# A change to a kernel

A Trainium2 kernel in raw Bass. Each change is traced through the code before it is run; then its result is given, and at the end why.

## The inputs

From the reference program:

~~~python
kernel_name = 'mk_prb_d2_jaxref_r4_139f95'
~~~

The reference program's inputs, by name, type and shape:

~~~text
L0_attn_x: float32 [4, 1024, 256]
L0_attn_W_qkv: float32 [256, 768]
L0_attn_b_qkv: float32 [768]
L0_attn_W_out: float32 [256, 256]
L0_attn_b_out: float32 [256]
L0_ffn_Wq: float32 [256, 256]
L0_ffn_routers: float32 [255, 256]
L0_ffn_leaf_keys: float32 [256, 256]
L0_ffn_leaf_values: float32 [256, 256]
L0_ffn_Wout_w: float32 [256, 256]
L0_ffn_Wout_b: float32 [256]
L1_attn_W_kqv: float32 [256, 768]
L1_attn_b_kqv: float32 [768]
L1_attn_W_o: float32 [256, 256]
L1_attn_b_o: float32 [256]
L1_ffn_router_w: float32 [256, 8]
L1_ffn_gate_w: float32 [8, 256, 256]
L1_ffn_up_w: float32 [8, 256, 256]
L1_ffn_down_w: float32 [8, 256, 256]
L1_ffn_shared_gate_w: float32 [256, 512]
L1_ffn_shared_up_w: float32 [256, 512]
L1_ffn_shared_down_w: float32 [512, 256]
~~~

## The kernel

This version passes the check below. Parts that the changes do not touch are left out, as marked.

~~~python
from contextlib import ExitStack
import concourse.bass as bass
from concourse import mybir
F32 = mybir.dt.float32
BF16 = mybir.dt.bfloat16
F32R = mybir.dt.float32r
ACT = mybir.ActivationFunctionType
ALU = mybir.AluOpType
AX = mybir.AxisListType
P = 128
B, T, D = 4, 1024, 256
N = B * T
NT = N // P
TB = T // P
KD = D // P
H, DK = 16, 16
NODE = 255
DEPTH = 8
E, ES = 8, 2
EA = E + ES
FF = 256
C = 512
NC_ = T // C
EPS = 1e-5
SCALE = 1.0 / DK ** 0.5
NEG = -1.0e30
LOWEST = -3.0e38
HP = 7
G4 = 4
NG = H // G4
PAIRS = [(0, 0), (0, 1), (1, 0), (1, 1), (0, 2), (2, 0)]
ROWS = len(PAIRS) * DK
ROWS_M = ROWS + 3
class Steps:
    def __init__(self, eng, sem):
        self.eng, self.sem, self.at, self.n, self.outer = eng, sem, 0, 0, []
    def did(self, instruction):
        instruction.then_inc(self.sem, 1)
        self.n += 1
        self.eng.wait_ge(self.sem, self.at + self.n)
    def enter(self, i, per):
        self.outer.append((self.at, self.n))
        self.at, self.n = self.at + self.n + i * per, 0
    def leave(self, count, per):
        assert self.n == per, (self.n, per)
        self.at, self.n = self.outer.pop()
        self.n += count * per
def spread(main, other):
    merged, k = [], 0
    for i, item in enumerate(main):
        merged.append(item)
        upto = len(other) * (i + 1) // len(main)
        merged += other[k:upto]
        k = upto
    return merged
steps = [(qc, kt) for qc in range(NC_) for kt in range(4 * (qc + 1))]
units = [(hh, i, part) for hh in range(G4) for i in range(TB) for part in range(1 + (i >= 4))]
NS_, NU = len(steps), len(units)
AT = NU // 8
KQ_ORDER = [0, 2, 1, 3]
NV = NC_ * EA
NQ = 2 * NV
def outputs(first, end):
    return [(e, 0, j - lag) for j in range(first, end + 1) for e, lag in (("O1", 0), ("O3", 1), ("O2", 0), ("O4", 1))
            if first <= j - lag < end]
def attention_order():
    order = [("A", 0, u) for u in range(NU)] + [("N", 0, 0), ("NT", 0, 0), ("R", 0, 0)]
    early = outputs(0, TB // 2)
    pending = None
    for g in range(NG):
        order += [("S0", g, 0), ("S1", g, 0)]
        for t in range(NS_):
            found = []
            if g + 1 < NG:
                found = [("A", g + 1, u) for u in range(AT * t, min(NU, AT * t + AT))]
                if AT * t < NU <= AT * t + AT:
                    found.append(("N", g + 1, 0))
            more = t + 1 < NS_
            order += found[0:2] + [("S0", g, t + 1)] * more + found[2:3] + [("S1", g, t + 1)] * more
            order += found[3:4] + [("PV", g, t)] + found[4:]
            if pending:
                order.append(pending)
                pending = None
            if AT * (t - 1) < NU <= AT * t and g + 1 < NG:
                order.append(("NT", g + 1, 0))
            if g + 1 == NG and t >= 5:
                order += early[:3]
                del early[:3]
            if t + 1 == NS_ or steps[t + 1][0] != steps[t][0]:
                order.append(("CE", g, steps[t][0]))
                pending = ("CT", g, steps[t][0])
            if g == 0 and t == 0:
                order.append(("STATS", 0, 0))
            if g == 0 and t == 2:
                order.append(("RT", 0, 0))
    return order + early + [pending] + outputs(TB // 2, TB)
def tile_order():
    order = [(e, 0) for e in ("T0", "T1", "T1L", "T2", "T3")]
    for j in range(TB):
        back, more = j > 0, j + 1 < TB
        for e in ("H0", "K0", "H1", "K0L", "H2", "K1", "T0", "K1A", "H3", "T1", "H4", "H5", "T1L", "H6",
                  "T2", "H7", "H8", "T3", "H9", "H10"):
            if e[0] == "H":
                order.append((e, j))
            elif e[0] == "K" and back:
                order.append((e, j - 1))
            elif e[0] == "T" and more:
                order.append((e, j + 1))
    return order + [(e, TB - 1) for e in ("K0", "K0L", "K1", "K1A")]
def expert_order():
    order = []
    for q in range(NQ + 2):
        for e, lag in (("G", 0), ("X", 1), ("U", 0), ("D", 2), ("M", 0)):
            if 0 <= q - lag < NQ:
                order.append((e, q - lag))
    return order
ATTENTION, TILES, EXPERTS = attention_order(), tile_order(), expert_order()
BOTH = spread(EXPERTS, TILES)
USES = [e for e in TILES if e[0] in ("T1", "T2", "T3", "K0", "K1")]
TILE_USE = {e: n for n, e in enumerate(USES)}
LAST_READ = {"T1": "xlow_ready", "T2": "half_ready", "T3": "tanh_done", "K0": "clow_ready", "K1": "x2_done"}
OWN = [(HP, HP + (H - HP + 1) // 2), (HP + (H - HP + 1) // 2, H)]
SHARE = [(0, 3), (3, 5), (5, HP)]
def output_banks(u):
    if u <= TB // 2:
        return 0, 1, u
    return (0, 3)[u % 2], (1, 4)[u % 2], u - 1
def q_span(qc, kt):
    first = max(qc * C, kt * P)
    return first, (qc + 1) * C - first
def build(nc, x, w_qkv, b_qkv, w_out, b_out0, wq, routersT, leafT, woutT, wout_b, w_kqv, b_kqv, b_kq, w_o,
          b_o, router_w, w_gate, w_up, w_down, out):
    ctx = ExitStack()
    with ctx:
        def sb(name, shape, dt=F32):
            return ctx.enter_context(nc.sbuf_tensor(name, shape, dt))
        xs = sb("xs", [P, NT, D])
        wqkv_r = sb("wqkv_r", [P, 2, KD, 3 * D], F32R)
        rq_r = sb("rq_r", [P, 2, KD, D], F32R)
        wout_r = sb("wout_r", [P, 2, KD, D], F32R)
        lw_r = sb("lw_r", [P, 2, KD, D], F32R)
        wkqv_r = sb("wkqv_r", [P, 2, KD, 3 * D], F32R)
        wo_r = sb("wo_r", [P, 2, KD, D], F32R)
        rw_r = sb("rw_r", [P, 2, KD, E], F32R)
        rw_s = sb("rw_s", [P, KD, E])
        bias_r = sb("bias_r", [2, 6 * D], F32R)
        BQKV, BOUT, BV, BO = 0, 3 * D, 4 * D, 5 * D
        ones_r = sb("ones_r", [2, P], F32R)
        bkq = sb("bkq", [P, 4])
        ident = sb("ident", [P, P])
        identb = sb("identb", [P, P], BF16)
        mask_n = sb("mask_n", [P, P], BF16)
        mask_t = sb("mask_t", [P, P], BF16)
        one = sb("one", [P, 1])
        pause = sb("pause", [P, 1])
        idle = sb("idle", [P, 3])
        half = sb("half", [P, TB])
        st = sb("st", [P, 2 * TB, 6])
        mv = sb("mv", [P, 2 * TB, 2])
        var = sb("var", [P, 2 * TB])
        rstd = sb("rstd", [P, 2 * TB])
        xbT = sb("xbT", [P, 2, KD, T], F32R)
        nmp = sb("nmp", [P, G4, TB, 2])
        nm = sb("nm", [P, TB, G4])
        nmr = sb("nmr", [P, TB, G4])
        nmb = sb("nmb", [P, TB, G4], BF16)
        ns = sb("ns", [P, TB, 3, G4])
        rc = sb("rc", [P, G4, G4])
        LG = sb("LG", [P, TB, E])
        LP = sb("LP", [P, TB, E])
        CMB = sb("CMB", [P, TB, E])
        lmax = sb("lmax", [P, TB])
        lsum = sb("lsum", [P, TB])
        top8 = sb("top8", [P, TB, 8])
        rep8 = sb("rep8", [P, TB, 8])
        xn2 = [sb(f"xn2_{i}", [P, D]) for i in range(2)]
        AREA = 26944
        base = nc.sbuf_base
        arena = sb("arena", [P, AREA])
        free, pieces = [0], []
        def take(shape, dt=F32, rows=P):
            words = 1
            for n in shape:
                words *= n
            if dt == BF16:
                words //= 2
            pieces.append(nc.alloc_sbuf_tensor_at(f"piece{len(pieces)}", [rows, *shape], dt, offset=base + 4 * free[0]))
            free[0] += (words + 7) // 8 * 8
            assert free[0] <= AREA, free[0]
            return pieces[-1][(slice(None),) * (1 + len(shape))]
        parts = take([4, 3, T], BF16)
        QS = [take([G4, T], BF16) for _ in range(2)]
        KS = [take([G4, T], BF16) for _ in range(2)]
        rest_at, free[0] = free[0], 0
        QS.append(take([G4, T], BF16))
        KS.append(take([G4, T], BF16))
        assert free[0] <= 4 * 3 * T // 2
        free[0] = 4 * 3 * T // 2 + G4 * T // 2
        cT = [take([2, KD, P], F32R) for _ in range(2)]
        free[0] = rest_at
        pt_at = free[0]
        PT = [take([G4, C]) for _ in range(2)]
        vaug = take([TB, H, 32])
        ctxN = take([TB, D])
        CA = take([C])
        NR = take([T], BF16, rows=3 * G4)
        cT8 = take([T], rows=E)
        free[0] = pt_at
        XF = [take([C]) for _ in range(2)]
        RR = take([C])
# ... lines 211 to 214 left out
        SG = [take([C]) for _ in range(2)]
        HS = [take([C]) for _ in range(2)]
        HF = [take([C]) for _ in range(2)]
        h_at = free[0]
        HR = [take([2, C], F32R) for _ in range(4)]
        tiles_at = free[0]
        free[0] = h_at
        YT = take([KD, NC_, C])
# ... lines 223 to 247 left out
        PS = ctx.enter_context(nc.psum_tensor("PS", [P, 8, C], F32))
        ACC, TILE = 3, 7
        scr_parts = nc.dram_tensor("scr_parts", (4, P, 3, T), BF16).ap()
        scr_ones = nc.dram_tensor("scr_ones", (3 * G4, T), BF16).ap()
        scr_cmb = nc.dram_tensor("scr_cmb", (EA, T), F32).ap()
        scr_w = nc.dram_tensor("scr_w", (EA, P, 2, KD, 3 * FF), F32).ap()
        s = {name: ctx.enter_context(nc.semaphore(name)) for name in (
# ... lines 255 to 260 left out
            "aug_ready ln_ready lnT_done bhigh_ready blow2_ready kq_done kq_evac parts_ready "
            "parts_stored v_done v_evac lshifted lprobs_ready cmb_ready cmbT_done cmbT_ready "
            "cmb_stored stack0 stack1 stack2 neg0 neg1 neg2 a_scored a_maxed ns_ready nsT_done nr_ready "
            "s_scored p_ready pv_done c_evac ctxT_done cn_done woT_done wohigh_ready wolow_ready "
            "wo_done wo_added "
# ... lines 266 to 271 left out
        def W(eng, name, b, per, c):
            if c > 0:
                eng.wait_ge(s[name] if isinstance(name, str) else name, b * per + c)
        block = ctx.enter_context(nc.Block())
        @block.sync
        def _(sp):
# ... lines 278 to 305 left out
            def attention(b):
                def store_parts(n):
                    W(sp, "parts_ready", b, 8, 4 * n + 4)
                    for blk in KQ_ORDER[2 * n:2 * n + 2]:
                        sp.dma_start(scr_parts[blk], parts[:, blk, :, :]).then_inc(s["parts_stored"], 16)
                def load_stack(g):
                    if g % 2 == 0:
                        W(sp, "parts_stored", b, 64, 32 * (g // 2) + 32)
                    W(sp, "pv_done", b, NG * NS_, NS_ * (g - 2))
                    p0 = (g % 2) * G4 * DK
                    for dst, base, side in ((KS, 0, 1), (QS, 2, 0)):
                        for r, pair in enumerate(PAIRS):
                            src = scr_parts[base + g // 2, p0:p0 + G4 * DK, pair[side], :]
                            sp.dma_start(dst[g % 3][r * DK:(r + 1) * DK, :, :],
                                         src.rearrange("(h d) t -> d h t", d=DK)).then_inc(stack[g % 3], 16)
                    if g < 3:
                        sp.dma_start(KS[g][ROWS:ROWS_M, :, :], scr_ones.rearrange("(p h) t -> p h t", h=G4)).then_inc(stack[g], 16)
                def load_neg(g):
                    W(sp, "nr_ready", b, 2 * NG, 2 * g + 2)
                    for p in range(3):
                        sp.dma_start(QS[g % 3][ROWS + p:ROWS + p + 1, :, :], NR[p * G4:(p + 1) * G4, :]).then_inc(neg[g % 3], 16)
                store_parts(0)
                load_stack(0)
# ... lines 329 to 338 left out
            def load_cb(e, slot):
                src = scr_cmb[bass.ds(e, 1), :].partition_broadcast(P).rearrange("p o t -> p (o t)")
                sp.dma_start(cb[slot], src).then_inc(ec[slot], 16)
            def experts(b):
                W(sp, "pv_done", b, NG * NS_, NG * NS_)
                W(sp, "cmb_stored", b, 16, 16)
                for e in range(2):
                    load_cb(e, e)
                for e in range(2, EA):
                    W(sp, "hf_ready", b, NQ, 4 * (e - 1))
                    load_cb(e, e % 2)
                W(sp, "y_added", b, TB, TB)
                ov = out.rearrange("(b n p) d -> b p n d", p=P, b=B)
                sp.dma_start(ov[bass.ds(b, 1), :, :, :].rearrange("o p n d -> p (o n) d"),
                             xs[:, bass.ds(b * TB, TB), :]).then_inc(s["stored"], 16)
# ... lines 354 to 362 left out
        def _(pool):
            G = nc.gpsimd
# ... lines 365 to 372 left out
            step.did(G.memset(half[:, :], -0.5))
            step.did(G.memset(mask_n[:, :], 0.0))
            step.did(G.memset(mask_t[:, :], 0.0))
            step.did(G.affine_select(out=mask_n[:, :], in_=mask_n[:, :], compare_op=ALU.is_ge, fill=NEG,
                                     base=0, pattern=[[-1, P]], channel_multiplier=1))
            step.did(G.affine_select(out=mask_t[:, :], in_=mask_t[:, :], compare_op=ALU.is_ge, fill=NEG,
                                     base=0, pattern=[[1, P]], channel_multiplier=-1))
            G.tensor_scalar(identb[:, :], ident[:, :], 1.0, None, ALU.mult).then_inc(s["const_done"], 1)
            def power(n, sl):
                pool.wait_ge(s["var_ready"], n)
                lo = sl * TB
                G.tensor_tensor(rstd[:, lo:lo + TB], var[:, lo:lo + TB], half[:, :], ALU.pow).then_inc(s["rstd_ready"], 1)
            def tile(kind, j, bt):
                if kind[0] != "H":
                    return
                h, sl, g = int(kind[1:]), j % 2, gates[j % 2]
                q, k, v = (qkv[sl][:, :, i, :] for i in range(3))
                if h < len(SHARE):
                    a, z = SHARE[h]
                    if h == 0:
                        W(pool, "qkv_ready", bt, TB, j + 1)
                        W(pool, "part_reduced", bt, 2 * TB, 2 * j)
                    i = G.tensor_tensor(prod[:, a:z, :, :], q[:, a:z, :].unsqueeze(2).to_broadcast([P, z - a, H, DK]),
                                        k.unsqueeze(1).to_broadcast([P, z - a, H, DK]), ALU.mult)
                    if h == len(SHARE) - 1:
                        i.then_inc(s["mulp_done"], 1)
                levels = {3: range(0, 5), 4: range(5, 6), 5: range(6, 7), 9: range(7, 8)}.get(h, ())
                for l in levels:
# ... lines 401 to 406 left out
                    if l == DEPTH - 1:
                        W(pool, "backT_done", bt, TB, j - 1)
                    to = leaf[sl] if l == DEPTH - 1 else tree[l].rearrange("p (n c) -> p n c", c=2)
                    step.did(G.tensor_tensor(to[:, :, 1], tree[l - 1], g[:, m - 1:2 * m - 1], ALU.mult))
                    i = G.tensor_tensor(to[:, :, 0], tree[l - 1], to[:, :, 1], ALU.subtract)
                    if l < DEPTH - 1:
                        step.did(i)
                    else:
                        i.then_inc(s["leaf_ready"], 1)
                if 6 <= h < 6 + len(SHARE):
                    a, z = SHARE[h - 6]
                    if h == 6:
                        W(pool, "probs_ready", bt, TB, j + 1)
                        W(pool, "part_reduced", bt, 2 * TB, 2 * j + 1)
                    i = G.tensor_tensor(prod[:, a:z, :, :], prob[:, a:z, :].unsqueeze(2).to_broadcast([P, z - a, DK, H]),
                                        v.rearrange("p g d -> p d g").unsqueeze(1).to_broadcast([P, z - a, DK, H]), ALU.mult)
                    if h - 6 == len(SHARE) - 1:
                        i.then_inc(s["mulp_done"], 1)
            def expert(kind, q, b):
                if kind != "M":
                    return
                v = q // 2
                e, c = divmod(v, 2)
                if q % 4 == 2 and 2 <= e + 1 < EA:
                    W(pool, "y_done", b, NQ, 4 * e)
                    rest(2)
                    load_weights(e + 1)
                if v % 2 == 0 and q % 2 == 0:
                    W(pool, ec[e % 2], b, 16 * 5, 16 * (e // 2 + 1))
                W(pool, "hs_ready", b, NQ, q + 1)
                W(pool, "hlow_ready", b, NQ, q - 1)
                G.tensor_tensor(HF[q % 2], HS[q % 2], cb[e % 2][:, c * C:(c + 1) * C], ALU.mult).then_inc(s["hf_ready"], 1)
            def rest(i):
                G.tensor_tensor(idle[:, i:i + 1], one[:, :], one[:, :], ALU.mult)
            def load_weights(e):
                G.dma_start(ww[e % 2], scr_w[e]).then_inc(ew[e % 2], 16)
            def both(b, events):
                for kind, n in events:
                    if kind[0] in "THK":
                        tile(kind, n, b + 1)
                    else:
                        expert(kind, n, b)
            def start(b):
                W(pool, "ln_ready", b, TB, 1)
                rest(0)
                G.memset(vaug[:, :, :, DK:32], 1.0).then_inc(s["aug_ready"], 1)
                W(pool, "pv_done", b, NG * NS_, 3 * NS_)
                rest(1)
                for e in range(2):
                    load_weights(e)
# ... lines 457 to 475 left out
        def _(dve):
            V = nc.vector
            step = Steps(dve, s["d_step"])
            def low(to, whole, high):
                return V.tensor_tensor(to, whole, high.bitcast(F32), ALU.subtract)
            def norm_stats(tile0, sl, first=0):
                lo = sl * TB
                V.memset(pause[:, :], 0.0)
                for j in range(first, TB):
                    i = V.bn_stats(st[:, lo + j, :], xs[:, tile0 + j, :])
                step.did(i)
                V.memset(pause[:, :], 0.0)
                for j in range(TB):
                    i = V.bn_aggr(mv[:, lo + j, :], st[:, lo + j, :])
                step.did(i)
                V.tensor_scalar(var[:, lo:lo + TB], mv[:, lo:lo + TB, 1], EPS, None, ALU.add).then_inc(s["var_ready"], 1)
            V.memset(nmp[:, :, :, :], LOWEST)
            V.memset(rep8[:, :, :], -1.0)
            dve.wait_ge(s["x_loaded"], 16)
# ... lines 495 to 505 left out
            def tile(kind, j, bt):
                sl = j % 2
                q, k, v = (qkv[sl][:, :, i, :] for i in range(3))
                def scores(a, z):
                    return V.tensor_tensor(prod[:, a:z, :, :], q[:, a:z, :].unsqueeze(2).to_broadcast([P, z - a, H, DK]),
                                           k.unsqueeze(1).to_broadcast([P, z - a, H, DK]), ALU.mult)
                def values(a, z):
                    return V.tensor_tensor(prod[:, a:z, :, :], prob[:, a:z, :].unsqueeze(2).to_broadcast([P, z - a, DK, H]),
                                           v.rearrange("p g d -> p d g").unsqueeze(1).to_broadcast([P, z - a, DK, H]), ALU.mult)
                def summed(a, z):
                    return V.tensor_reduce(att[:, a:z, :], prod[:, a:z, :, :], AX.X, ALU.add)
                if kind == "T0":
                    W(dve, "xT_done", bt, TB, j - 1)
# ... lines 519 to 533 left out
                elif kind in ("H4", "H10"):
                    n = 2 * j + 1 + (kind == "H10")
                    W(dve, "mulp_done", bt, 2 * TB, n)
                    summed(0, HP).then_inc(s["part_reduced"], 1)
                    W(dve, "part_reduced", bt, 2 * TB, n)
                    if kind == "H10":
                        W(dve, "backT_done", bt, TB, j - 1)
                        V.tensor_tensor(ctx0[sl], att, mx.unsqueeze(2).to_broadcast([P, H, DK]), ALU.mult).then_inc(s["ctx_ready"], 1)
                elif kind == "H5":
                    step.did(V.tensor_reduce(mx, att, AX.X, ALU.max))
                    V.tensor_tensor(att, att, mx.unsqueeze(2).to_broadcast([P, H, H]), ALU.subtract).then_inc(s["shifted"], 1)
                elif kind == "H6":
                    W(dve, "probs_ready", bt, TB, j + 1)
                    step.did(V.tensor_reduce(sums, prob, AX.X, ALU.add))
                    V.reciprocal(mx, sums)
                    if j > 0:
                        V.bn_stats(st[:, TB + j - 1, :], xs[:, bt * TB + (j - 1), :])
                    step.did(values(*OWN[0]))
                elif kind == "H7":
                    step.did(values(*OWN[1]))
                elif kind == "H8":
                    summed(*OWN[0])
                elif kind == "H9":
                    summed(*OWN[1])
                elif kind == "K0L":
                    W(dve, "chigh_ready", bt, TB, j + 1)
                    i = low(clT[sl][:, 1, :, :], PS[:, TILE, :].rearrange("p (k t) -> p k t", k=4), clT[sl][:, 0, :, :])
                    i.then_inc(s["clow_ready"], 1)
                elif kind == "K1A":
                    W(dve, "out_done", bt, TB, j + 1)
                    V.tensor_tensor(xs[:, bt * TB + j, :], PS[:, TILE, 0:D], xs[:, bt * TB + j, :], ALU.add).then_inc(s["x2_done"], 1)
            def expert(kind, q, b):
                if kind == "M":
                    W(dve, "silu_done", b, NQ, q + 1)
                    W(dve, "gu_done", b, 2 * NQ, 2 * q + 2)
                    W(dve, "hf_ready", b, NQ, q - 1)
                    V.tensor_tensor(HS[q % 2], SG[q % 2], PS[:, (2 * q + 1) % 3, :], ALU.mult).then_inc(s["hs_ready"], 1)
                elif kind == "X":
                    W(dve, "hhigh_ready", b, NQ, q + 1)
                    low(HR[q % 4][:, 1, :], HF[q % 2], HR[q % 4][:, 0, :]).then_inc(s["hlow_ready"], 1)
            def both(b, events):
                for kind, n in events:
                    if kind[0] in "THK":
                        tile(kind, n, b + 1)
                    else:
                        expert(kind, n, b)
                for j in range(TB):
                    W(dve, "yT_done", b, TB, j + 1)
                    V.tensor_tensor(xs[:, b * TB + j, :], PS[:, j % 2, 0:D], xs[:, b * TB + j, :], ALU.add).then_inc(s["y_added"], 1)
            def attention(b, more):
                dve.wait_ge(s["x2_done"], b * TB + TB)
                norm_stats(b * TB, 1, TB - 1)
                dve.wait_ge(s["rstd_ready"], b * 2 + 2)
                for j in range(TB):
                    W(dve, "lnT_done", b, TB, j - 1)
                    V.tensor_scalar(xn2[j % 2][:, :], xs[:, b * TB + j, :], mv[:, TB + j, 0:1], rstd[:, TB + j:TB + j + 1],
                                    ALU.subtract, ALU.mult).then_inc(s["ln_ready"], 1)
                    if j >= 1:
                        low_xb(b, j - 1)
                low_xb(b, TB - 1)
                for u in range(8):
                    blk, c = KQ_ORDER[u // 2], u % 2
                    to = [parts[:, blk, p, c * C:(c + 1) * C] for p in range(3)]
                    W(dve, "kq_evac", b, 8, u + 1)
                    step.did(V.tensor_copy(to[0], XF[u % 2]))
                    step.did(V.tensor_tensor(RR, XF[u % 2], to[0], ALU.subtract))
                    step.did(V.tensor_copy(to[1], RR))
                    V.tensor_tensor(to[2], RR, to[1], ALU.subtract).then_inc(s["parts_ready"], 1)
                    if u < 7:
                        W(dve, "parts_ready", b, 8, u + 1)
                for kind, g, u in ATTENTION:
                    if kind == "A":
                        hh, i, part = units[u]
                        w = min(C, (i + 1) * P - part * C)
                        W(dve, "a_scored", b, NG * NU, g * NU + u + 1)
                        V.tensor_reduce(nmp[:, hh, i, part:part + 1], PS[:, u % 2, 0:w], AX.X, ALU.max).then_inc(s["a_maxed"], 1)
                    elif kind == "N":
                        W(dve, "a_maxed", b, NG * NU, (g + 1) * NU)
                        W(dve, "nsT_done", b, 2 * NG, 2 * g)
                        step.did(V.tensor_reduce(nm[:, :, :].rearrange("p i h -> p h i"), nmp[:, :, :, :], AX.X, ALU.max))
                        step.did(V.tensor_scalar(nm[:, :, :], nm[:, :, :], -1.0, None, ALU.mult))
                        step.did(V.tensor_copy(nmb[:, :, :], nm[:, :, :]))
                        V.tensor_copy(ns[:, :, 0, :], nmb[:, :, :])
                        step.did(V.tensor_tensor(nmr[:, :, :], nm[:, :, :], nmb[:, :, :], ALU.subtract))
                        step.did(V.tensor_copy(nmb[:, :, :], nmr[:, :, :]))
                        V.tensor_copy(ns[:, :, 1, :], nmb[:, :, :])
                        V.tensor_tensor(ns[:, :, 2, :], nmr[:, :, :], nmb[:, :, :], ALU.subtract).then_inc(s["ns_ready"], 1)
                    elif kind == "STATS":
                        if more:
                            norm_stats((b + 1) * TB, 0)
                    elif kind == "R":
                        W(dve, "v_evac", b, TB, TB)
                        step.did(V.tensor_reduce(lmax[:, :], LG[:, :, :], AX.X, ALU.max))
                        V.tensor_tensor(LP[:, :, :], LG[:, :, :], lmax[:, :].unsqueeze(2).to_broadcast([P, TB, E]),
                                        ALU.subtract).then_inc(s["lshifted"], 1)
                        W(dve, "lprobs_ready", b, 1, 1)
                        step.did(V.tensor_reduce(lsum[:, :], LP[:, :, :], AX.X, ALU.add))
                        step.did(V.reciprocal(lmax[:, :], lsum[:, :]))
                        step.did(V.tensor_tensor(LP[:, :, :], LP[:, :, :], lmax[:, :].unsqueeze(2).to_broadcast([P, TB, E]), ALU.mult))
                        V.memset(pause[:, :], 0.0)
                        for j in range(TB):
                            i = V.max(top8[:, j, :], LP[:, j, :])
                        step.did(i)
                        step.did(V.tensor_copy(rep8[:, :, 0:2], top8[:, :, 0:2]))
                        V.memset(pause[:, :], 0.0)
                        for j in range(TB):
                            i = V.match_replace(out=CMB[:, j, :], in_to_replace=rep8[:, j, :], in_values=LP[:, j, :], imm_value=0.0)
                        step.did(i)
                        V.tensor_tensor(CMB[:, :, :], LP[:, :, :], CMB[:, :, :], ALU.subtract).then_inc(s["cmb_ready"], 1)
                    elif kind == "CT":
                        k = 2 * g + u
                        W(dve, "ctxT_done", b, 2 * NG, k + 1)
                        got = PS[:, 2, :].rearrange("p (q h e) -> p q h e", q=4, h=G4)
                        step.did(V.reciprocal(rc[:, :, :], got[:, :, :, DK]))
                        V.tensor_tensor(ctxN[:, 4 * u:4 * u + 4, g * G4 * DK:(g + 1) * G4 * DK].rearrange("p q (h d) -> p q h d", d=DK),
                                        got[:, :, :, 0:DK], rc[:, :, :].unsqueeze(3).to_broadcast([P, 4, G4, DK]),
                                        ALU.mult).then_inc(s["cn_done"], 1)
                    elif kind == "O2":
                        W(dve, "wohigh_ready", b, TB, u + 1)
                        low(cT[u % 2][:, 1, :, :], PS[:, output_banks(u)[0], 0:D].rearrange("p (k t) -> p k t", k=KD),
                            cT[u % 2][:, 0, :, :]).then_inc(s["wolow_ready"], 1)
                    elif kind == "O4":
                        W(dve, "wo_done", b, TB, u + 1)
                        V.tensor_tensor(xs[:, b * TB + u, :], PS[:, output_banks(u)[1], 0:D], xs[:, b * TB + u, :], ALU.add).then_inc(s["wo_added"], 1)
            def low_xb(b, j):
                W(dve, "bhigh_ready", b, TB, j + 1)
                t = slice(j * P, (j + 1) * P)
                low(xbT[:, 1, :, t], PS[:, 4 + j % 2, 0:D].rearrange("p (k t) -> p k t", k=KD), xbT[:, 0, :, t]).then_inc(s["blow2_ready"], 1)
            dve.wait_ge(s["rstd_ready"], 1)
            marks = [i for i, e in enumerate(TILES) if e[0] in ("H1", "H8")][:EA]
            for i, (kind, j) in enumerate(TILES):
                tile(kind, j, 0)
                if i in marks:
                    e = marks.index(i)
                    dve.wait_ge(s["ehigh_done"], e + 1)
                    low(ehl[e % 2][:, 1, :, :], eraw[e % 2], ehl[e % 2][:, 0, :, :]).then_inc(s["elow_done"], 1)
            dve.wait_ge(s["others_loaded"], 16 * (B - 1))
            for slot in range(2):
                dve.wait_ge(e_stored[slot], 16 * (EA // 2))
            per = 4 + 8 * 3 + NG * 5 + 7 + 2 * NG + 6 * TB
            with dve.Fori(0, B - 1) as b:
                step.enter(b, per)
                attention(b, True)
                dve.wait_ge(s["rstd_ready"], b * 2 + 3)
                both(b, BOTH)
                step.leave(B - 1, per)
            attention(B - 1, False)
            both(B - 1, EXPERTS)
        @block.scalar
        def _(act):
            A = nc.scalar
# ... lines 685 to 712 left out
            def expert(kind, q, b):
                if kind == "G":
                    W(act, "gu_done", b, 2 * NQ, 2 * q + 1)
                    W(act, "hs_ready", b, NQ, q - 1)
                    A.activation(SG[q % 2], PS[:, (2 * q) % 3, :], ACT.Silu).then_inc(s["silu_done"], 1)
                elif kind == "X":
                    W(act, "hf_ready", b, NQ, q + 1)
                    W(act, "y_done", b, NQ, q - 3)
                    A.copy(HR[q % 4][:, 0, :], HF[q % 2]).then_inc(s["hhigh_ready"], 1)
            def both(b, events):
                for kind, n in events:
                    if kind[0] in "THK":
                        tile(kind, n, b + 1)
                    else:
                        expert(kind, n, b)
                W(act, "y_done", b, NQ, NQ)
                A.copy(YT[:, 0, :, :], PS[:, ACC:ACC + 2, :])
                A.copy(YT[:, 1, :, :], PS[:, ACC + 2:ACC + 4, :]).then_inc(s["y_evac"], 1)
            def attention(b):
# ... lines 732 to 739 left out
                for j in range(TB):
# ... lines 741 to 743 left out
                    A.copy(vaug[:, j, :, 0:DK], PS[:, 4 + j % 2, 0:D].rearrange("p (h d) -> p h d", d=DK))
                    A.copy(LG[:, j, :], PS[:, 4 + j % 2, D:D + E]).then_inc(s["v_evac"], 1)
                for kind, g, u in ATTENTION:
                    if kind == "NT":
                        for c in range(2):
                            W(act, "nsT_done", b, 2 * NG, 2 * g + c + 1)
                            if c == 0 and g > 0:
                                W(act, neg[g - 1], b, 48 * (1 + (g == 1)), 48)
                            A.copy(NR[:, c * C:(c + 1) * C], PS[0:3 * G4, 2, :]).then_inc(s["nr_ready"], 1)
# ... lines 753 to 766 left out
                    elif kind == "CE":
                        k = 2 * g + u
                        W(act, "pv_done", b, NG * NS_, g * NS_ + (4 if u == 0 else NS_))
                        W(act, "ctxT_done", b, 2 * NG, k)
                        A.copy(CA, PS[:, 7, :]).then_inc(s["c_evac"], 1)
# ... lines 772 to 800 left out
        def _(pe):
            M = nc.tensor
            def three(to, left, right, start, stop=True, blocks=range(KD)):
                passes = [(k, a, z) for k in blocks for a, z in ((0, 0), (0, 1), (1, 0))]
                for n, (k, a, z) in enumerate(passes):
                    last = M.matmul(to, left(a, k), right(z, k), start=start and n == 0, stop=stop and n + 1 == len(passes))
                return last
            def bias(to, at, n):
                M.matmul(to, ones_r[:, :], bias_r[:, at:at + n], start=True, stop=False)
            pe.wait_ge(s["folds_loaded"], 64)
            for bank, left, right in ((0, wq_s, rT_s), (2, lT_s, wwT_s)):
                for m in range(KD):
                    for k in range(KD):
                        last = M.matmul(PS[:, bank + m, 0:D], left[:, k, m * P:(m + 1) * P], right[:, k, :], start=k == 0, stop=k == KD - 1)
            last.then_inc(s["fold_done"], 1)
            pe.wait_ge(s["const_done"], 1)
            pe.wait_ge(s["consts_ready"], 1)
# ... lines 818 to 820 left out
            def tile(kind, j, bt):
# ... lines 822 to 827 left out
                if kind == "T1":
                    W(pe, "xn_ready", bt, TB, j + 1)
                    for k in range(KD):
                        last = M.transpose(PS[:, TILE, k * P:(k + 1) * P], xn[sl][:, k * P:(k + 1) * P], ident[:, :])
                    last.then_inc(s["xT_done"], 1)
                elif kind in ("T2", "T3"):
                    left = lambda a, k: xnT[sl][:, a, k, :]
                    if kind == "T2":
                        W(pe, "xlow_ready", bt, TB, j + 1)
                        bias(PS[:, TILE, :], BQKV, C)
                        three(PS[:, TILE, :], left, lambda z, k: wqkv_r[:, z, k, 0:C], False).then_inc(s["proj1_done"], 1)
                    else:
                        bias(PS[:, TILE, 0:D], BQKV + C, D)
                        three(PS[:, TILE, 0:D], left, lambda z, k: wqkv_r[:, z, k, C:3 * D], False)
                        three(PS[:, TILE, D:2 * D], left, lambda z, k: rq_r[:, z, k, :], True).then_inc(s["proj2_done"], 1)
                elif kind == "K0":
                    W(pe, "leaf_ready", bt, TB, j + 1)
                    W(pe, "ctx_ready", bt, TB, j + 1)
                    c, lf = ctx0[sl].rearrange("p h d -> p (h d)"), leaf[sl].rearrange("p n c -> p (n c)")
                    for k in range(4):
                        a = (c, lf)[k // 2]
                        last = M.transpose(PS[:, TILE, k * P:(k + 1) * P], a[:, k % 2 * P:(k % 2 + 1) * P], ident[:, :])
                    last.then_inc(s["backT_done"], 1)
                elif kind == "K1":
                    W(pe, "clow_ready", bt, TB, j + 1)
                    to = PS[:, TILE, 0:D]
                    bias(to, BOUT, D)
                    three(to, lambda a, k: clT[sl][:, a, k, :], lambda z, k: wout_r[:, z, k, :], False, stop=False)
                    three(to, lambda a, k: clT[sl][:, a, 2 + k, :], lambda z, k: lw_r[:, z, k, :], False).then_inc(s["out_done"], 1)
            def expert(kind, q, b):
                v, f = divmod(q, 2)
                e, c = divmod(v, 2)
                if kind in ("G", "U"):
                    n = 2 * q + (kind == "U")
                    if kind == "G" and q == 4 * e:
                        W(pe, ew[e % 2], b, 16 * 5, 16 * (e // 2 + 1))
                    if n >= 3:
                        W(pe, "hs_ready" if (n - 3) % 2 else "silu_done", b, NQ, (n - 3) // 2 + 1)
                    o = (n % 2) * FF + f * P
                    three(PS[:, n % 3, :], lambda a, k: ww[e % 2][:, a, k, o:o + P], lambda z, k: xbT[:, z, k, c * C:(c + 1) * C],
                          True).then_inc(s["gu_done"], 1)
                elif kind == "D":
                    W(pe, "hlow_ready", b, NQ, q + 1)
                    for m in range(KD):
                        last = three(PS[:, ACC + 2 * m + c, :], lambda a, k: ww[e % 2][:, a, k, 2 * FF + m * P:2 * FF + (m + 1) * P],
                                     lambda z, k: HR[q % 4][:, z, :], e == 0 and f == 0, stop=e == EA - 1 and f == 1, blocks=[f])
                    last.then_inc(s["y_done"], 1)
            def both(b, events):
                for kind, n in events:
                    if kind[0] in "THK":
                        tile(kind, n, b + 1)
                    else:
                        expert(kind, n, b)
                W(pe, "y_evac", b, 1, 1)
                for j in range(TB):
                    W(pe, "y_added", b, TB, j - 1)
                    for m in range(KD):
                        last = M.transpose(PS[:, j % 2, m * P:(m + 1) * P], YT[:, m, j // 4, (j % 4) * P:(j % 4 + 1) * P], ident[:, :])
                    last.then_inc(s["yT_done"], 1)
            def attention(b):
                for j in range(TB):
                    W(pe, "ln_ready", b, TB, j + 1)
                    W(pe, "blow2_ready", b, TB, j - 1)
                    for k in range(KD):
                        last = M.transpose(PS[:, 4 + j % 2, k * P:(k + 1) * P], xn2[j % 2][:, k * P:(k + 1) * P], ident[:, :])
                    last.then_inc(s["lnT_done"], 1)
                for u in range(8):
                    m, c = KQ_ORDER[u // 2], u % 2
                    if u == 0:
                        W(pe, "blow2_ready", b, TB, TB)
                    W(pe, "kq_evac", b, 8, u - 3)
                    three(PS[:, u % 4, :], lambda a, k: wkqv_r[:, a, k, m * P:(m + 1) * P], lambda z, k: xbT[:, z, k, c * C:(c + 1) * C],
                          True).then_inc(s["kq_done"], 1)
                for j in range(TB):
                    W(pe, "v_evac", b, TB, j - 1)
                    left = lambda a, k: xbT[:, a, k, j * P:(j + 1) * P]
                    to = PS[:, 4 + j % 2, 0:D]
                    bias(to, BV, D)
                    three(to, left, lambda z, k: wkqv_r[:, z, k, 2 * D:3 * D], False)
                    three(PS[:, 4 + j % 2, D:D + E], left, lambda z, k: rw_r[:, z, k, :], True).then_inc(s["v_done"], 1)
                W(pe, "kq_evac", b, 8, 8)
                for kind, g, u in ATTENTION:
                    Q, K = QS[g % 3], KS[g % 3]
                    if kind == "A":
                        hh, i, part = units[u]
                        w = min(C, (i + 1) * P - part * C)
                        if u == 0:
                            n = 16 * 2 * len(PAIRS)
                            W(pe, stack[g % 3], b, n + 16 + n * (g % 3 == 0), n + 16 + n * (g == 3))
                        W(pe, "a_maxed", b, NG * NU, g * NU + u - 1)
                        diag = (i + 1) * P - part * C <= C
                        last = M.matmul(PS[:, u % 2, 0:w], Q[0:ROWS, hh, i * P:(i + 1) * P], K[0:ROWS, hh, part * C:part * C + w],
                                        start=True, stop=not diag)
                        if diag:
                            last = M.matmul(PS[:, u % 2, w - P:w], identb[:, :], mask_n[:, :], start=False, stop=True)
                        last.then_inc(s["a_scored"], 1)
                    elif kind == "NT":
                        W(pe, "ns_ready", b, NG, g + 1)
                        W(pe, "cn_done", b, 2 * NG, 2 * (g - 1) + 1)
                        for c in range(2):
                            if c == 1:
                                W(pe, "nr_ready", b, 2 * NG, 2 * g + 1)
                            for j in range(4):
                                last = M.transpose(PS[0:3 * G4, 2, j * P:(j + 1) * P], ns[:, 4 * c + j, :, :].rearrange("p a h -> p (a h)"), ident[:, :])
                            last.then_inc(s["nsT_done"], 1)
                    elif kind == "RT":
                        W(pe, "cmb_ready", b, 1, 1)
                        W(pe, "nr_ready", b, 2 * NG, 2)
                        for c in range(2):
                            W(pe, "cmbT_ready", b, 2, c)
                            for j in range(4):
                                last = M.transpose(PS[0:E, 2, j * P:(j + 1) * P], CMB[:, 4 * c + j, :], ident[:, :])
                            last.then_inc(s["cmbT_done"], 1)
                    elif kind in ("S0", "S1"):
                        qc, kt = steps[u]
                        q0, w = q_span(qc, kt)
                        p = int(kind[1])
                        if u == 0 and p == 0:
                            W(pe, neg[g % 3], b, 48 * (1 + (g % 3 == 0)), 48 * (g // 3 + 1))
                        W(pe, "p_ready", b, 2 * NG * NS_, 2 * (g * NS_ + u) + p - 1)
                        for hh in (2 * p, 2 * p + 1):
                            diag = q0 == kt * P
                            last = M.matmul(PS[:, 3 + hh, 0:w], K[0:ROWS_M, hh, kt * P:(kt + 1) * P], Q[0:ROWS_M, hh, q0:q0 + w],
                                            start=True, stop=not diag)
                            if diag:
                                last = M.matmul(PS[:, 3 + hh, 0:P], identb[:, :], mask_t[:, :], start=False, stop=True)
                        last.then_inc(s["s_scored"], 1)
                    elif kind == "PV":
                        qc, kt = steps[u]
                        q0, w = q_span(qc, kt)
                        W(pe, "p_ready", b, 2 * NG * NS_, 2 * (g * NS_ + u) + 2)
                        if kt == 0:
                            W(pe, "c_evac", b, 2 * NG, 2 * g + qc)
                            if g == 0:
                                W(pe, "v_evac", b, TB, TB)
                        for hh in range(G4):
                            last = M.matmul(PS[32 * hh:32 * hh + 32, 7, q0 - qc * C:q0 - qc * C + w], vaug[:, kt, g * G4 + hh, :],
                                            PT[u % 2][:, hh, 0:w], start=kt == 0, stop=kt == 4 * qc + 3)
                        last.then_inc(s["pv_done"], 1)
                    elif kind == "CT":
                        k = 2 * g + u
                        W(pe, "c_evac", b, 2 * NG, k + 1)
                        W(pe, "cn_done", b, 2 * NG, k)
                        W(pe, "nr_ready", b, 2 * NG, 2 * min(NG, g + 1 + u))
                        W(pe, "cmbT_ready", b, 2, 2)
                        for j in range(4):
                            last = M.transpose(PS[:, 2, j * P:(j + 1) * P], CA[:, j * P:(j + 1) * P], ident[:, :])
                        last.then_inc(s["ctxT_done"], 1)
                    elif kind == "O1":
                        W(pe, "cn_done", b, 2 * NG, 2 * (NG - 1) + 1 + u // 4)
                        W(pe, "wolow_ready", b, TB, output_banks(u)[2])
                        for k in range(KD):
                            last = M.transpose(PS[:, output_banks(u)[0], k * P:(k + 1) * P], ctxN[:, u, k * P:(k + 1) * P], ident[:, :])
                        last.then_inc(s["woT_done"], 1)
                    elif kind == "O3":
                        W(pe, "wolow_ready", b, TB, u + 1)
                        W(pe, "wo_added", b, TB, output_banks(u)[2])
                        to = PS[:, output_banks(u)[1], 0:D]
                        bias(to, BO, D)
                        three(to, lambda a, k: cT[u % 2][:, a, k, :], lambda z, k: wo_r[:, z, k, :], False).then_inc(s["wo_done"], 1)
                W(pe, "wo_added", b, TB, TB)
            for kind, j in TILES:
                tile(kind, j, 0)
            with pe.Fori(0, B - 1) as b:
                attention(b)
                both(b, BOTH)
            attention(B - 1)
            both(B - 1, EXPERTS)
def kernel(**inputs):
    import numpy as np
# ... lines 998 to 1013 left out
    }
    nc = bacc.Bacc("TRN2", target_bir_lowering=False, num_devices=1)
    laid = {k: np.ascontiguousarray(v) for k, v in laid.items()}
    aps = [nc.dram_tensor(f"in_{k}", v.shape, mybir.dt.from_np(v.dtype), kind="ExternalInput").ap() for k, v in laid.items()]
    out = nc.dram_tensor("out_0", (N, D), F32, kind="ExternalOutput").ap()
    build(nc, *aps, out)
    r = run_bass_kernel_spmd(nc, [{f"in_{k}": v for k, v in laid.items()}], core_ids=[0])
    return r.results[0]["out_0"].reshape(B, T, D)
~~~

## The check

Each version is built for the chip and then run in the instruction-level simulator with its race detector on. The run must end, and the outputs must be finite and agree with the reference within bounds. A version can fail by a data race, a semaphore race, a deadlock, NaN or inf, wrong values, a read of memory that it has not written, or a refusal by the build. The simulator fills memory that was never written with NaN and refuses most reads of bytes that still belong to an earlier tile. The race detector takes semaphore waits and drains, with what follows from them, as order. Queue order serves between TensorE's matmuls and transposes, except in the row-tile case below; on another engine it does not order a compute instruction's write after an earlier compute instruction's read, whatever the distance. It also counts as data races, when nothing orders them, two engines on one PSUM bank and 32-partition quadrant, reads included; two matmuls from different row tiles of one tiling mode into one bank and quadrant; and two Pool instructions in which different Q7 cores both read or both write the same 16 partitions, the cores being counted from each operand's start partition. A wait on an engine's compute instruction covers its earlier compute instructions. Most reads of SBUF or PSUM bytes last written under another tensor's name are refused, padding included.

## Change 1, to the kernel above

~~~diff
--- before.py
+++ after.py
@@ -121,6 +121,8 @@
 LAST_READ = {"T1": "xlow_ready", "T2": "half_ready", "T3": "tanh_done", "K0": "clow_ready", "K1": "x2_done"}
 OWN = [(HP, HP + (H - HP + 1) // 2), (HP + (H - HP + 1) // 2, H)]
 SHARE = [(0, 3), (3, 5), (5, HP)]
+def a_banks(g):
+    return (0, 1, 3, 4, 5, 6) if g == 0 else (0, 1)
 def output_banks(u):
     if u <= TB // 2:
         return 0, 1, u
@@ -606,7 +608,7 @@
                         hh, i, part = units[u]
                         w = min(C, (i + 1) * P - part * C)
                         W(dve, "a_scored", b, NG * NU, g * NU + u + 1)
-                        V.tensor_reduce(nmp[:, hh, i, part:part + 1], PS[:, u % 2, 0:w], AX.X, ALU.max).then_inc(s["a_maxed"], 1)
+                        V.tensor_reduce(nmp[:, hh, i, part:part + 1], PS[:, a_banks(g)[u % len(a_banks(g))], 0:w], AX.X, ALU.max).then_inc(s["a_maxed"], 1)
                     elif kind == "N":
                         W(dve, "a_maxed", b, NG * NU, (g + 1) * NU)
                         W(dve, "nsT_done", b, 2 * NG, 2 * g)
@@ -914,12 +916,16 @@
                         if u == 0:
                             n = 16 * 2 * len(PAIRS)
                             W(pe, stack[g % 3], b, n + 16 + n * (g % 3 == 0), n + 16 + n * (g == 3))
-                        W(pe, "a_maxed", b, NG * NU, g * NU + u - 1)
+                        if g == 0 and u == 0:
+                            W(pe, "v_evac", b, TB, TB)
+                        ring = a_banks(g)
+                        W(pe, "a_maxed", b, NG * NU, g * NU + u - (len(ring) - 1))
+                        bank = ring[u % len(ring)]
                         diag = (i + 1) * P - part * C <= C
-                        last = M.matmul(PS[:, u % 2, 0:w], Q[0:ROWS, hh, i * P:(i + 1) * P], K[0:ROWS, hh, part * C:part * C + w],
+                        last = M.matmul(PS[:, bank, 0:w], Q[0:ROWS, hh, i * P:(i + 1) * P], K[0:ROWS, hh, part * C:part * C + w],
                                         start=True, stop=not diag)
                         if diag:
-                            last = M.matmul(PS[:, u % 2, w - P:w], identb[:, :], mask_n[:, :], start=False, stop=True)
+                            last = M.matmul(PS[:, bank, w - P:w], identb[:, :], mask_n[:, :], start=False, stop=True)
                         last.then_inc(s["a_scored"], 1)
                     elif kind == "NT":
                         W(pe, "ns_ready", b, NG, g + 1)
~~~

### Trace

Step 1. Hunks in order.
- Module level: new `a_banks(g)`, which returns PSUM banks (0,1,3,4,5,6) for g = 0 and (0,1) otherwise.
- DVE "A": the `tensor_reduce` source bank goes from `u % 2` to `a_banks(g)[u % len]`. Its wait and increment are unchanged.
- PE "A": a new `v_evac` wait at g = 0, u = 0. The `a_maxed` threshold goes from u-1 to u-(len-1), and both matmuls write `PS[:, bank, ...]`.

No semaphore, SBUF buffer or shape is added.

Step 2. Do writer and reader name the same bank? PE uses `ring[u % len(ring)]` with `ring = a_banks(g)`, and DVE uses the same expression. `units` has 4 heads × (4×1 + 4×2) = 48 entries, so NU = 48. At g = 0, u = 0..5 take banks 0,1,3,4,5,6, u = 6 takes bank 0, u = 23 takes bank 6, and u = 47 (47 % 6 = 5) takes bank 6. DVE waits for `a_scored` at g*48+u+1, which PE's u-th last matmul increments. Width w is the same formula on both sides. The reads match the writes.

Step 3. Is the new reuse distance right? In g = 0 unit u overwrites what unit u-6 left, so unit u-6 must be reduced, meaning a_maxed ≥ u-5. The line gives `g * NU + u - (len(ring) - 1)` = u-5. For u = 6 that is 1, which is unit 0 reduced. For u = 23 it is 18, units 0..17, and 17 was the last in bank 6. For u = 47 it is 42, units 0..41, and 41 is the one in bank 6. For g ≥ 1, len = 2 gives u-1, the old threshold. `W` skips c ≤ 0, so u = 0..5 of g = 0 have no a_maxed wait, in any batch; their first-use safety must come from other waits.

Step 4. First use of each bank within a batch.
- Banks 0 and 1: last written by kq units (`PS[:, u % 4, :]`, u = 4 and 5). PE has `W(pe, "kq_evac", b, 8, 8)` before the ATTENTION loop.
- Bank 3: kq units 3 and 7, covered by the same wait. The incrementing lines of kq_evac are left out. The DVE code uses kq_evac u+1 before reading XF, consistent with one increment per unit on evacuation.
- Banks 4 and 5: the LN transposes, then the v projections `PS[:, 4 + j % 2, ...]`. Without a wait, j = 6 and 7 could still be being read by ScalarE. The added `W(pe, "v_evac", b, TB, TB)` demands all eight. The increment sits on the LG copy, the later of the two visible ACT copies per j, so the vaug copy is covered too. DVE's reads of these banks in `low_xb` end in blow2_ready, and PE waits for TB of them at kq u = 0.
- Bank 6: not used by LN, kq or v. In later batches its previous users are the expert accumulators (ACC + 2m + c = 3..6), read by ACT's two YT copies. The second copy carries y_evac, and `both` on PE waits for y_evac before the yT transposes, hence before the next attention. In batch 0 nothing printed touched bank 6; the fold matmuls use banks 0..3.

Every bank has its closing line.

Step 5. Does the new wait deadlock? ACT makes v_evac before its ATTENTION loop. The lines just before are partly left out. Its printed inputs are v_done from PE, issued before this wait, and vaug, whose memset on Pool waits only for ln_ready 1 before raising aug_ready. Pool's pv_done wait comes after that increment. PE's v loop already waits for v_evac j-1, so ACT reaches the sixth evacuation; the last two follow from v_done 7 and 8, which have been issued. DVE, which releases XF during kq, does so before its own A events. Nothing for v_evac needs an A matmul.

Can the larger ring hang? DVE waits for a_scored u+1 and PE runs at most six units ahead. DVE at unit 0 needs only PE unit 0. No cycle.

Step 6. Can S0 or S1 overwrite banks 3..6 before DVE has reduced the last g = 0 units? S0 at t = 0 writes banks 3 and 4, S1 banks 5 and 6. Their p_ready thresholds are -1 and 0, so no wait there. The order is all A of g = 0, then N, NT, R, then S0. At NT PE waits `ns_ready` at g+1 = 1. DVE raises ns_ready after `W(dve, "a_maxed", b, NG * NU, (g + 1) * NU)`, that is 48. The wait on the later DVE instruction covers all 48 reductions, so the DVE reads of banks 3..6 are ordered before S0 on PE's own queue.

Step 7. The switch from ring six to ring two: g = 1, u = 0 writes bank 0 with threshold 48+0-1 = 47, and u = 1 writes bank 1 with 48. The last g = 0 users of those banks are units 42 and 43. Both thresholds exceed them, and NT already enforced 48. For g = 1, DVE reads only banks 0 and 1 while S0/S1 and ACT work on 3..6: no bank shared there.

Step 8. Does another engine touch banks 3..6 during g = 0? ACT's P events are partly left out; PE increments s_scored only after S0/S1, which follow NT. CE reads bank 7; NT, RT and CT use bank 2. O events take banks 3 and 4 only for u > TB//2 and at the end of g = 3, after every A. Tile events use bank 7 and lie in `both`. No overlap is found in the printed lines.

Step 9. PSUM flags and tiles. The first A matmul has `start=True`, and the Trainium skill's PSUM page says this clears the bits of the whole bank in the written quadrants and overwrites. Stale v, kq or accumulator data therefore cannot leak in. The diagonal matmul adds into w-P:w of the same bank as its partner, both in `bank`. Groups in different banks do not clear each other's bits. Output width is at most 512 fp32, one bank. DVE reads only 0:w, all written by the matmul. Against earlier matmuls in banks 4 and 5, including the 2-row bias, the v_evac wait orders completion, so row tiles do not matter across that boundary.

Step 10. Semaphores and counts. v_evac and a_maxed get no new increments and no clears, and the thresholds are monotone with b*TB and b*192 added. No `step.did` was added, so `per` stands. `bank` and `ring` are locals of `attention`. PV's later v_evac wait is redundant but harmless.

Step 11. Weighing. The riskiest new access is the A matmul into banks 4 and 5 right behind the v evacuation, closed by the added `v_evac` TB wait; next is S0 into banks 3..6, closed by ns_ready through a_maxed 48. No fault is left on the printed lines. The forecast is that it passes with unchanged values.

Verdict before the run: it passes the check (chance of passing: 95 in 100).

### Result

The version passed the check.

## Why change 1 passed

A near version failed with a data race:

~~~text
PsumBankConflict: PSUM bank conflict (core 0): PE WRITE(PS) and the earlier Activation READ(PS) both use PSUM bank 4, partitions 0-31, and nothing orders them: the earlier instruction is Activation instruction #104 and engine PE is only synchronized with Activation instructions through #102.
Prior Instruction I-5611 : ACT TensorCopy out=[dt.float32@LG_set+48:[[64, 128], [1, 8]]] in=[dt.float32@PS_set+2304:[[4096, 128], [1, 8]]]  update:S[v_evac]++1
[cut]
~~~

From that version to this one:

~~~diff
--- before.py
+++ after.py
@@ -917,4 +917,6 @@
                             n = 16 * 2 * len(PAIRS)
                             W(pe, stack[g % 3], b, n + 16 + n * (g % 3 == 0), n + 16 + n * (g == 3))
+                        if g == 0 and u == 0:
+                            W(pe, "v_evac", b, TB, TB)
                         ring = a_banks(g)
                         W(pe, "a_maxed", b, NG * NU, g * NU + u - (len(ring) - 1))
~~~

The riskiest new access is the score matmul of g = 0 into banks 4 and 5. Those banks have just held the v projections, `PS[:, 4 + j % 2, ...]`, which ScalarE evacuates with two copies per j. The v loop on PE waits only for `v_evac` j-1, so at j = 7 PE knows of six evacuations; those of j = 6 and 7 may still be reading.

The ring (0, 1, 3, 4, 5, 6) puts unit 3 on bank 4, and for u = 0 to 5 the `a_maxed` count is at most 0, so `W` skips it. The line that keeps this right is `W(pe, "v_evac", b, TB, TB)` at g = 0, u = 0. The increment sits on the later copy, into `LG`.

The near version lacks exactly that wait. Its message names the copy with output offset 48 = 6 × 8, which is j = 6, reading offset 2304 = 4 × 512 + 256, bank 4. PE was synchronized through #102, which fits the end of j = 5; the PE writer is likely unit 3, since its id is cut. Bank 5 and j = 7 are exposed by the same reasoning, not run.

The rule, one PSUM bank and quadrant for one engine at a time, is in the message and on the Trainium skill's PSUM page, which makes it a hardware error.

The trace in hindsight. Step 4 decided it: it found that j = 6 and 7 could still be being read and closed them with the added wait, and the near version's message names j = 6.

Step 8 has one false phrase: "Tile events use bank 7 and lie in `both`". Batch 0's tiles also run before the loop, in `for kind, j in TILES: tile(kind, j, 0)`; they precede attention, so its conclusion stands. Step 7's "DVE reads only banks 0 and 1" is too narrow: that holds for its A events, while its CT events also read bank 2, `PS[:, 2, :]`. Bank 2 is not among banks 3..6, so that conclusion stands too.

Step 5 rested partly on left-out ACT lines before `v_evac`, step 4 on the unseen `kq_evac` increments, and step 8 on the partly unseen ACT events. The pass settles those doubts for the simulator: no deadlock and no conflict was reported.

To carry over. When a PSUM ring is widened onto banks that an earlier phase used, check the first use of each new bank against the last evacuating read of that phase: the ring's own reuse wait skips those first trips, and the old phase's wait may cover all but its last two evacuations.
